# Two-layer graph attention with top-2 mixture-of-experts feed-forward blocks

A Trainium2 kernel in raw Bass, and a series of changes to it. Each change is traced through the code, then its result is given.

The kernel runs two layers over 64 token tiles held in `X`: graph attention in eight groups of eight tiles, then a second normalisation, routing and expert feed-forward with two experts per token. TensorE projects, scores, transposes and multiplies into eight PSUM banks, ScalarE evacuates, scales and exponentiates, VectorE does statistics, softmax, ELU sums and the split of tokens into two half-precision parts, and GpSimd prepares masks, low parts of weights and indirect transfers. Between the phases `normalise` writes token blocks to a four-place ring `y32`, from which an eight-place ring `y16` is filled for the transposes. Semaphore pairs, one semaphore per layer, order the engines; those that the four compute engines raise start with a credit of `AHEAD` = 16, so `at(n)` asks for n pieces of work.

## The inputs

The reference program's inputs, by name, type and shape:

~~~text
x: float32 [128, 64, 256]
adj: int32 [128, 64, 64]
L0_gnn_W: float32 [256, 256]
L0_gnn_a: float32 [512, 1]
L0_ffn_router_w: float32 [8, 256]
L0_ffn_w1: float32 [8, 256, 256]
L0_ffn_b1: float32 [8, 256]
L0_ffn_w2: float32 [8, 256, 256]
L0_ffn_b2: float32 [8, 256]
L1_gnn_W: float32 [256, 256]
L1_gnn_a: float32 [512, 1]
L1_ffn_Wg: float32 [256, 8]
L1_ffn_bg: float32 [8]
L1_ffn_bias: float32 [8]
L1_ffn_W1: float32 [8, 256, 512]
L1_ffn_b1: float32 [8, 512]
L1_ffn_W2: float32 [8, 512, 256]
L1_ffn_b2: float32 [8, 256]
~~~

## The kernel

This version passes the check below. Parts that the changes do not touch are left out, as marked.

~~~python
import concourse.bass as bass
from concourse import mybir
from contextlib import ExitStack
F32 = mybir.dt.float32
F16 = mybir.dt.float16
BF16 = mybir.dt.bfloat16
I16 = mybir.dt.int16
I32 = mybir.dt.int32
U32 = mybir.dt.uint32
U8 = mybir.dt.uint8
ALU = mybir.AluOpType
ACT = mybir.ActivationFunctionType
AX = mybir.AxisListType
P = 128
GRAPHS = 128
NODES = 64
D = 256
KC = D // P
TOKENS = GRAPHS * NODES
TILES = TOKENS // P
WA = D + 2
GT = 8
GROUPS = TILES // GT
E = 8
TOPK = 2
SLOT = 256
ST = SLOT // P
SLOTS = TOKENS * TOPK // SLOT + E
STILES = SLOTS * ST
SU = 4
SV = SU * ST
AHEAD_G = 12
HID = (256, 512)
NEG_BIG = -9000000000000000.0
EPS = 1e-5
LEAK = 0.2
WSCALE = 64.0
AHEAD = 16
PAIRS = TOPK * TILES
BATCH = 16
EMPTY = (127 - PAIRS // 2) * P
def at(n):
    return n + AHEAD
def build(nc, x_in, adj, W_gnn, a_gnn, router, gate_b, gate_bias, w1, b1, w2, b2, out):
    ctx = ExitStack()
    with ctx:
        def sb(name, shape, dt=F32):
            return ctx.enter_context(nc.sbuf_tensor(name, shape, dt))
        def sem(name):
            return ctx.enter_context(nc.semaphore(name))
        def sem2(name):
            return [ctx.enter_context(nc.semaphore(f"{name}_{L}")) for L in range(2)]
        table = [nc.dram_tensor(f"split_tokens_{L}", (TOKENS, 2 * D), F16, kind="Internal").ap() for L in range(2)]
        yslots = nc.dram_tensor("expert_outputs_0", (STILES * P, D), F32, kind="Internal").ap()
        ytokens = nc.dram_tensor("expert_outputs_1", (TOPK * TOKENS + STILES * P, D), F32, kind="Internal").ap()
        X = sb("X", [P, TILES * D])
        WREG = sb("WREG", [P, E * 8 * HID[1]], F16)
# ... lines 58 to 99 left out
        def carve(n, start=None):
            if start is not None:
                used[0] = start
            a = arena[:, used[0]:used[0] + n]
            used[0] += n
            assert used[0] <= 9728
            return a
# ... lines 107 to 138 left out
        o_sb = carve(SV * D)
        bank = [ctx.enter_context(nc.psum_tensor(f"bank{k}", [P, 512], F32)) for k in range(8)]
        go = sem("go")
        pool_tick = sem("pool_tick")
        const_pool = sem("const_pool")
        const_ready = sem("const_ready")
        gnn_in = sem2("gnn_in")
        small_in = sem("small_in")
        b2_in = sem("b2_in")
        setup_dve = sem("setup_dve")
        setup_mm = sem("setup_mm")
        x_loaded = [sem(f"x_loaded_{k}") for k in range(4)]
        adj_loaded, out_stored = [sem(f"adj_loaded_{k}") for k in range(2)], sem("out_stored")
        weights_loaded = [sem2(f"weights_loaded_{k}") for k in range(2)]
        y_stored = [sem2(f"y_stored_{k}") for k in range(4)]
        gathered = [sem(f"gathered_{k}") for k in range(SU)]
        stored = [sem(f"stored_{k}") for k in range(SU)]
        y_gathered = [sem(f"y_gathered_{k}") for k in range(4)]
        scattered = [sem(f"scattered_{k}") for k in range(SV)]
        c_loaded = [sem(f"c_loaded_{k}") for k in range(4)]
        own = sem("dve_own")
        tables_ready, mask_ready, pool_diag, scaled, split_done, x_plus_y = by_pool = [sem2(n) for n in (
            "tables_ready", "mask_ready", "pool_diag", "scaled", "split_done", "x_plus_y")]
        xT_mm, Wh_mm, E_mm, PT_mm, H_mm, yT_mm, logit_mm, rank_mm, inv_mm, T_mm, h_mm, o_mm = by_pe = [sem2(n) for n in (
            "xT_mm", "Wh_mm", "E_mm", "PT_mm", "H_mm", "yT_mm", "logit_mm", "rank_mm", "inv_mm", "T_mm", "h_mm", "o_mm")]
        (act_diag, exp_done, PT_ev, Wh_ev, elu_exp, xT_ev, y_ready, sd_ready, high_ready, e2_ready, h_act) = by_act = [sem2(n) for n in (
            "act_diag", "exp_done", "PT_ev", "Wh_ev", "elu_exp", "xT_ev", "y_ready", "sd_ready",
            "high_ready", "e2_ready", "h_act")]
        (combined, var_ready, rstd_ready, sm_ready, norm_ready, relu_added, x_done, rs2_ready, hi_ready, yT_ev, yl_ready, gap_ready,
         msum_ready, hot_ready, slots_ready, T_ev, h_split, o_ev) = by_dve = [sem2(n) for n in (
            "combined", "var_ready", "rstd_ready", "sm_ready", "norm_ready", "relu_added", "x_done", "rs2_ready", "hi_ready",
            "yT_ev", "yl_ready", "gap_ready", "msum_ready", "hot_ready", "slots_ready", "T_ev", "h_split", "o_ev")]
        def credit(eng, sems):
            for pair in sems:
                for s in pair:
                    eng.sem_inc(s, AHEAD)
        def loop_wait(eng, s, value):
            eng.wait_ge(s, value)
            eng.wait_ge(go, 1)
        def used_before(L, i):
            return L > 0 or not isinstance(i, int) or i > 0
        class Chain:
            def __init__(self, eng, s):
                self.eng, self.s, self.n, self.base = eng, s, 0, 0
            def mark(self, ins):
                ins.then_inc(self.s, 1)
                self.n += 1
                return self.n
            def wait(self, n=None):
                loop_wait(self.eng, self.s, self.base + (self.n if n is None else n))
            def enter(self, i, per_turn):
                self.base, self.start, self.per = i * per_turn, self.n, per_turn
            def leave(self, turns):
                assert self.n - self.start == self.per, (self.n - self.start, self.per)
                self.base, self.n = 0, self.start + self.per * turns
# ... lines 194 to 197 left out
        TURNS = SLOTS // SU
        def cut(a, start, n):
            return a[:, start:start + n] if isinstance(start, int) else a[:, bass.ds(start, n)]
        def cut3(a, start, n):
            return a[:, start:start + n, :] if isinstance(start, int) else a[:, bass.ds(start, n), :]
        def xs(t, n=1):
            return cut(X, t * D, n * D)
        def one(name, t, n=1):
            return cut(cols, names.index(name) * TILES + t, n)
        def bc(a, n):
            return a.rearrange("p (m one) -> p m one", one=1).to_broadcast([P, a.shape[1], n])
        def rows(a, n):
            return a.rearrange("p (one m) -> p one m", one=1).to_broadcast([P, n, a.shape[1]])
        def w1_at(L, e, hl, kc, fc):
            return cut(WREG, e + ((hl * KC + kc) * HID[L] + fc * P), P)
        def w2_at(L, e, hl, fc):
            return cut(WREG, e + (4 * HID[L] + (hl * (HID[L] // P) + fc) * D), D)
        def weight_parts(L, e, k):
            n = 2 * HID[L]
            return (stage_w[:, n * k:n * (k + 1)],) + tuple(cut(WREG, e * (4 * n) + (2 * k + h) * n, n) for h in range(2))
        slot_regs = {}
        def of_slots(eng, table, i, n, per):
            if (eng, table.name) not in slot_regs:
                slot_regs[eng, table.name] = [eng.alloc_register(f"{table.name}_{k}") for k in range(SU + 2)]
            eng.reg_load(slot_regs[eng, table.name][:n], cut(table, i * SU, n))
            return [eng.snap(r, min_val=0, max_val=(E - 1) * per) for r in slot_regs[eng, table.name][:n]]
# ... lines 224 to 227 left out
            def load(i, h):
                for k in range(TOPK):
                    sp.dma_start(comb[:, (8 * h + 4 * k) * D:(8 * h + 4 * k + 4) * D].rearrange("p (t d) -> p t d", d=D),
                                 cut3(ytokens[0:TOPK * TOKENS, :].rearrange("(t p) d -> p t d", p=P), i * (4 * n) + (4 * h + TILES * k), 4)
                                 ).then_inc(c_loaded[h], 16)
            def store(t):
                sp.dma_start(cut3(out_dram, t, 4), xs(t, 4).rearrange("p (t d) -> p t d", d=D)).then_inc(out_stored, 16)
# ... lines 235 to 245 left out
        def combine(dve, ch, L):
            V = nc.vector
            marks = {}
            n = 4
            def add(k, i, h):
                for v in range(4):
                    t = i * (4 * n) + 4 * h + v
                    o = (8 * h + 4 * k + v) * D
                    ins = V.scalar_tensor_tensor(xs(t), comb[:, o:o + D], one(f"w{k + 1}", t), xs(t), ALU.mult, ALU.add)
                    if k == 1:
                        ins.then_inc(combined[L], 1)
                if k == 0:
                    marks[h] = ch.mark(ins)
            with dve.Fori(0, TILES // (4 * n)) as i:
                ch.enter(i, n)
                for h in range(n):
                    loop_wait(dve, c_loaded[h], i * 32 + 32)
                    add(0, i, h)
                    ch.wait(marks[h])
                    add(1, i, h)
            ch.leave(TILES // (4 * n))
        def wg(L, c, start, n):
            o = (L * KC + c) * WA + start
            return wg_sb[:, o:o + n]
        def s_of(g, j):
            return Wh[g % 2].rearrange("p (t c) -> p t c", c=WA)[:, :, D + j:D + j + 1].rearrange("p t one -> p (t one)")
        @block.sync
        def _(sp):
            sp.sem_inc(go, 1)
            for L in range(2):
                for h in range(4):
                    sp.sem_inc(y_stored[h][L], 16)
            def load_gnn(L):
                for c in range(KC):
                    sp.dma_start(wg(L, c, 0, D), W_gnn[L][c * P:(c + 1) * P, :]).then_inc(gnn_in[L], 16)
                sp.dma_start(a_rows[:, L * 2 * D:(L + 1) * 2 * D],
                             a_gnn[L].rearrange("f one -> one f").to_broadcast([P, 2 * D])).then_inc(gnn_in[L], 16)
            def load_x(c):
                if c >= 4:
                    sp.wait_ge(x_loaded[c % 4], 16 * (c // 4))
                sp.dma_start(xs(4 * c, 4).rearrange("p (t d) -> p t d", d=D),
                             xt_dram[:, 4 * c:4 * c + 4, :]).then_inc(x_loaded[c % 4], 16)
            def load_adj(g):
                if g >= 2:
                    sp.wait_ge(mask_ready[0], at(g - 1))
                sp.dma_start(adj_sb[g % 2].rearrange("p (t j) -> p t j", t=GT),
                             adj_dram[:, g * GT:(g + 1) * GT, :]).then_inc(adj_loaded[g % 2], 16)
# ... lines 293 to 300 left out
            with nc.allow_non_contiguous_dma(reason="vectors onto partitions"):
                for L in range(2):
                    base = L * E * HID[0] // P
                    sp.dma_start(b1T[:, base:base + E * HID[L] // P].rearrange("p (e c) -> p e c", e=E),
                                 b1[L].rearrange("e (c p) -> p e c", p=P)).then_inc(small_in, 16)
            sp.dma_start(rt_rows[:], router[0]).then_inc(small_in, 16)
            sp.dma_start(rt_sb[:, KC * E:2 * KC * E].rearrange("p (k n) -> p k n", k=KC),
                         router[1].rearrange("(k p) n -> p k n", p=P)).then_inc(small_in, 16)
            for k, v in enumerate((gate_b, gate_bias)):
                sp.dma_start(gb_bc[:, k * E:(k + 1) * E],
                             v.rearrange("(one e) -> one e", one=1).to_broadcast([P, E])).then_inc(small_in, 16)
            for L in range(2):
                F = HID[L]
                def load_weights(e, k):
                    n = F // P if k else KC
                    src = w2[L].rearrange("e (k p) n -> p (e k) n", p=P) if k else w1[L].rearrange("e (k p) f -> p (e k) f", p=P)
                    sp.wait_ge(split_done[L], at(2 * e + k - 1))
                    sp.dma_start(stage_w[:, 2 * F * k:2 * F * (k + 1)].rearrange("p (k f) -> p k f", k=n),
                                 cut3(src, e * n, n)).then_inc(weights_loaded[k][L], 16)
# ... lines 320 to 345 left out
        def _(pool):
            credit(pool, by_pool)
            n = 0
            def step(ins):
                nonlocal n
                n += 1
                ins.then_inc(const_pool, 1)
                pool.wait_ge(const_pool, n)
# ... lines 354 to 372 left out
            for L in range(2):
                F = HID[L]
# ... lines 375 to 383 left out
                def no_edges(g):
                    pool.wait_ge(adj_loaded[g % 2], 16 * (g // 2) + 16)
                    nc.gpsimd.tensor_scalar(no_edge[:, g * 512:(g + 1) * 512], adj_sb[g % 2], 0, None, ALU.is_le).then_inc(mask_ready[L], 1)
                def diagonal(g):
                    pool.wait_ge(Wh_ev[L], at(GT * g + GT))
                    pool.wait_ge(E_mm[L], at(g))
                    nc.gpsimd.tensor_tensor(diag.rearrange("p (t j) -> p t j", t=GT), rows(stacked_id[:], GT),
                                            bc(s_of(g, 1), NODES), ALU.mult).then_inc(pool_diag[L], 1)
# ... lines 392 to 401 left out
                def low_part(e, k):
                    stage, hi, lo = weight_parts(L, e, k)
                    pool.wait_ge(high_ready[L], at(e * 2 + k + 1))
                    nc.gpsimd.tensor_tensor(lo, stage, hi, ALU.subtract).then_inc(split_done[L], 1)
                if L == 0:
                    no_edges(0)
# ... lines 408 to 415 left out
                else:
                    for u in range(SU):
                        pool.wait_ge(stored[u], 16 * TURNS)
                    for g in range(GROUPS):
                        gather_outputs(g)
                        if g >= 2:
                            low_part((g - 2) // 2, g % 2)
                    for g in range(GROUPS - 2, GROUPS):
                        low_part(g // 2, g % 2)
                if L == 0:
                    with pool.Fori(0, TILES // 8) as i:
                        for q in range(4):
                            loop_wait(pool, y_ready[L], at(i * 4 + q + 1))
                            nc.gpsimd.tensor_tensor(xs(i * 8 + 2 * q, 2), xs(i * 8 + 2 * q, 2), y32[:, 2 * q * D:2 * (q + 1) * D],
                                                    ALU.add).then_inc(x_plus_y[L], 1)
                with pool.Fori(E // 2, E) as e:
                    for k in range(2):
                        stage, hi, lo = weight_parts(L, e, k)
                        loop_wait(pool, high_ready[L], at((e - (0 if L else E // 2)) * 2 + k + 1))
                        nc.gpsimd.tensor_tensor(lo, stage, hi, ALU.subtract).then_inc(split_done[L], 1)
                pool.wait_ge(gap_ready[L], at(1))
                for t_, n in ((lanes, P), (blocks, STILES)):
                    nc.gpsimd.iota(t_.rearrange("p (l t) -> p l t", t=BATCH), pattern=[[1, n], [0, BATCH]], base=0, channel_multiplier=0,
                                   allow_small_or_imprecise_dtypes=True).then_inc(tables_ready[L], 1)
                for h in range(4):
                    pool.wait_ge(y_stored[h][L], 16 + 16 * (TILES // 16))
                pool.wait_ge(slots_ready[L], at(1))
                def gather(t):
                    u = t % SV
                    if u % ST == 0 and t >= SV:
                        pool.wait_ge(T_mm[L], at(t // ST - SU + 1))
                    nc.gpsimd.indirect_dma_start(
                        out=gat[:, u * 512:(u + 1) * 512], out_offset=None, in_=table[L],
                        in_offset=bass.IndirectOffsetOnAxis(ap=gather_row[:, t:t + 1], axis=0)).then_inc(gathered[u // ST], 16)
                def scatter(t):
                    u = t % SV
                    if u % ST == 0:
                        pool.wait_ge(o_ev[L], at(t // ST + 1))
                    nc.gpsimd.indirect_dma_start(
                        out=ytokens, out_offset=bass.IndirectOffsetOnAxis(ap=scatter_row[:, t:t + 1], axis=0),
                        in_=o_sb[:, u * D:(u + 1) * D], in_offset=None).then_inc(scattered[u], 16)
                for t in range(AHEAD_G):
                    gather(t)
# ... lines 459 to 463 left out
        @block.tensor
        def _(pe):
            credit(pe, by_pe)
            mm = nc.tensor.matmul
            pe.wait_ge(const_ready, 1)
            for L in range(2):
                pe.wait_ge(gnn_in[L], 48)
                for c in range(KC):
                    last = mm(bank[5 + L][:, 0:D], ones32[:], wg(L, c, 0, D), start=c == 0, stop=c == KC - 1)
                last.then_inc(setup_mm, 1)
            def turn_x(L, n, q):
                if L == 0:
                    c = 2 * n + q // 2
                    pe.wait_ge(x_loaded[c % 4], 16 * (c // 4) + 16)
                else:
                    pe.wait_ge(combined[0], at(GT * n + 2 * q + 2))
                pe.wait_ge(xT_ev[L], at(4 * n + q - 1))
                for a in range(2):
                    for c in range(KC):
                        last = nc.tensor.transpose(bank[q % 2][:, (2 * a + c) * P:(2 * a + c + 1) * P],
                                                   xs(n * GT + 2 * q + a)[:, c * P:(c + 1) * P], ident[:])
                last.then_inc(xT_mm[L], 1)
            def project(L, n, q):
                pe.wait_ge(xT_ev[L], at(4 * n + q + 1))
                for a in range(2):
                    t = GT * n + 2 * q + a
                    pe.wait_ge(Wh_ev[L], at(t - 1))
                    for c in range(KC):
                        b = (q % 2) * 512 + (2 * a + c) * P
                        last = mm(bank[2 + t % 2][:, 0:WA], xT[:, b:b + P], wg(L, c, 0, WA), start=c == 0, stop=c == KC - 1)
                    last.then_inc(Wh_mm[L], 1)
            def edges(L, n):
                pe.wait_ge((act_diag if L else pool_diag)[L], at(n + 1))
                pe.wait_ge(sm_ready[L], at(n))
                mm(bank[4][:], same_graph[:], diag, start=True, stop=False)
                mm(bank[4][:].rearrange("p (t j) -> p t j", t=GT), ident[:], bc(s1_up if L else s_of(n, 0), NODES),
                   start=False, stop=True).then_inc(E_mm[L], 1)
            def turn_probs(L, g):
                pe.wait_ge(norm_ready[L], at(g + 1))
                pe.wait_ge(PT_ev[L], at(g))
                for t in range(GT):
                    for r in range(2):
                        pr = slice(r * NODES, (r + 1) * NODES)
                        last = mm(bank[5][pr, t * NODES:(t + 1) * NODES], scores[pr, t * NODES:(t + 1) * NODES],
                                  ident[pr, pr], start=True, stop=True)
                last.then_inc(PT_mm[L], 1)
            def attend(L, g, q):
                pe.wait_ge(PT_ev[L], at(g + 1))
                pe.wait_ge(relu_added[L], at(4 * g + q - 1))
                for a in range(2):
                    j = 2 * q + a
                    last = mm(bank[6 + q % 2][:, a * D:(a + 1) * D], probsT[:, j * P:(j + 1) * P],
                              Wh[g % 2][:, j * WA:j * WA + D], start=True, stop=True)
                last.then_inc(H_mm[L], 1)
            for L in range(2):
                F = HID[L]
                FC = F // P
                pe.wait_ge(setup_dve, L + 1)
                turn_x(L, 0, 0)
                turn_x(L, 0, 1)
# ... lines 524 to 530 left out
                for g in range(GROUPS):
                    n = g + 1
                    if n < GROUPS:
                        turn_x(L, n, 0)
                        turn_x(L, n, 1)
                        project(L, n, 0)
                        turn_x(L, n, 2)
                        project(L, n, 1)
                        turn_x(L, n, 3)
                    turn_probs(L, g)
                    if L == 0 and g == 5:
                        pe.wait_ge(small_in, 16 * 6)
                        pe.wait_ge(sm_ready[L], at(g + 1))
                        for c in range(KC):
                            last = nc.tensor.transpose(bank[4][:, c * E:(c + 1) * E], rt_rows[:, c * P:(c + 1) * P], ident[0:E, 0:E])
                        last.then_inc(setup_mm, 1)
                    if n < GROUPS:
                        project(L, n, 2)
                    attend(L, g, 0)
                    if n < GROUPS:
                        project(L, n, 3)
                    attend(L, g, 1)
                    attend(L, g, 2)
                    if L == 0 and g == 5:
                        pe.wait_ge(setup_dve, 3)
                    if n < GROUPS:
                        edges(L, n)
                    attend(L, g, 3)
                def turn_tokens(i, q):
                    pe.wait_ge(yl_ready[L], at(i * 8 + q + 1))
                    loop_wait(pe, yT_ev[L], at(i * 8 + q - 1))
                    for j in range(8):
                        last = nc.tensor.transpose(bank[q % 2][:, j * (P // 2):(j + 1) * (P // 2)].bitcast(F16),
                                                   y16[:, (8 * q + j) * P:(8 * q + j + 1) * P], ident16[:])
                    last.then_inc(yT_mm[L], 1)
                def logits(i, q):
                    p = i * 8 + q - 1
                    loop_wait(pe, yT_ev[L], at(p + 1))
                    for a in range(2):
                        for yh, kc in ((0, 0), (1, 0), (1, 1), (0, 1)):
                            n = E if yh else 2 * E
                            b = ((q - 1) % 2 * 8 + 4 * a + yh * KC + kc) * P
                            last = mm(cut(bank[6 + a], p * 2 * E, n), yT[:, b:b + P],
                                      rt16[:, (L * KC + kc) * 2 * E:(L * KC + kc) * 2 * E + n],
                                      start=(yh, kc) == (0, 0), stop=(yh, kc) == (0, 1))
                    last.then_inc(logit_mm[L], 1)
                for q in range(8):
                    turn_tokens(0, q)
# ... lines 579 to 584 left out
                logits(TILES // 16, 0)
                pe.wait_ge(yT_ev[L], at(TILES // 2))
                pe.wait_ge(msum_ready[L], at(1))
                mm(bank[0][:], before16[:], msum[:, 0:512], start=True, stop=True)
# ... lines 589 to 647 left out
        def _(act):
            credit(act, by_act)
            A = nc.scalar.activation
            def copy_xT(L, n, q):
                act.wait_ge(xT_mm[L], at(4 * n + q + 1))
                act.wait_ge(Wh_mm[L], at(GT * n + 2 * q - 2))
                A(xT[:, (q % 2) * 512:(q % 2 + 1) * 512], bank[q % 2][:], ACT.Copy).then_inc(xT_ev[L], 1)
            def scale_rows(L, n, j):
                t = GT * n + j
                if j == 0:
                    act.wait_ge(rstd_ready[L], at(n + 1))
                    act.wait_ge(H_mm[L], at(4 * n - 4))
                act.wait_ge(Wh_mm[L], at(t + 1))
                A(Wh[n % 2][:, j * WA:(j + 1) * WA], bank[2 + t % 2][:, 0:WA], ACT.Identity,
                  scale=one("rstd", t), bias=minus_one[:]).then_inc(Wh_ev[L], 1)
            def diagonal(L, n):
                act.wait_ge(Wh_ev[L], at(GT * n + GT))
                act.wait_ge(E_mm[L], at(n))
                for j in range(GT):
                    A(diag[:, j * NODES:(j + 1) * NODES], stacked_id[:], ACT.Identity, scale=s_of(n, 1)[:, j:j + 1])
                A(s1_up, s_of(n, 0), ACT.Identity, bias=plus_two[:]).then_inc(act_diag[L], 1)
            def deviation(L, n):
                act.wait_ge(var_ready[L], at(n + 1))
                A(one("sd", n * GT, GT), one("var", n * GT, GT), ACT.Sqrt, bias=eps_col[:]).then_inc(sd_ready[L], 1)
            def exponent(L, g):
                act.wait_ge(sm_ready[L], at(g + 1))
                A(scores, scores, ACT.Exp).then_inc(exp_done[L], 1)
            def copy_probs(L, g):
                act.wait_ge(PT_mm[L], at(g + 1))
                act.wait_ge(H_mm[L], at(4 * g))
                for r in range(2):
                    pr = slice(r * NODES, (r + 1) * NODES)
                    ins = A(probsT.rearrange("p (t c) -> p t c", t=GT)[pr, :, r * NODES:(r + 1) * NODES],
                            bank[5][pr, :].rearrange("p (t j) -> p t j", t=GT), ACT.Copy)
                ins.then_inc(PT_ev[L], 1)
            def exp_of_rows(L, g, q):
                act.wait_ge(H_mm[L], at(4 * g + q + 1))
                act.wait_ge(x_done[L], at(4 * g + q - 1))
                A(elu_e[q % 2], bank[6 + q % 2][:], ACT.Exp, bias=plus_one[:]).then_inc(elu_exp[L], 1)
            def high_part(L, e, k):
                stage, hi, _ = weight_parts(L, e, k)
                act.wait_ge(weights_loaded[k][L], e * 16 + 16)
                A(hi, stage, ACT.Copy, scale=WSCALE)
                A(stage, stage, ACT.Copy, scale=WSCALE).then_inc(high_ready[L], 1)
            for L in range(2):
                F = HID[L]
                FC = F // P
# ... lines 695 to 708 left out
                for g in range(GROUPS):
# ... lines 710 to 715 left out
                    if n < GROUPS:
                        scale_rows(L, n, 1)
                        copy_xT(L, n, 2)
                        scale_rows(L, n, 2)
                        scale_rows(L, n, 3)
                        copy_xT(L, n, 3)
                    copy_probs(L, g)
                    if n < GROUPS:
                        scale_rows(L, n, 4)
                        scale_rows(L, n, 5)
                    exp_of_rows(L, g, 0)
                    if n < GROUPS:
                        scale_rows(L, n, 6)
                        scale_rows(L, n, 7)
                    exp_of_rows(L, g, 1)
                    if n < GROUPS and L == 1:
                        diagonal(L, n)
                    exp_of_rows(L, g, 2)
                    exp_of_rows(L, g, 3)
                    if g + 2 < GROUPS:
                        deviation(L, g + 2)
                    if L == 1:
                        high_part(L, g // 2, g % 2)
                act.wait_ge(var_ready[L], at(GROUPS + 1))
                A(col["sd"], col["var"], ACT.Sqrt, bias=eps_col[:]).then_inc(sd_ready[L], 1)
                act.wait_ge(rs2_ready[L], at(1))
                def normalise(i, q):
                    p = i * 4 + q
                    loop_wait(act, yl_ready[L], at(p - 3))
                    if L == 0:
                        loop_wait(act, x_plus_y[L], at(p - 3))
                    for a in range(2):
                        t = 2 * p + a
                        b = (2 * q + a) * D
                        ins = A(y32[:, b:b + D], xs(t), ACT.Identity, scale=one("rs2", t), bias=one("nm2", t))
                    ins.then_inc(y_ready[L], 1)
                with act.Fori(0, TILES // 8) as i:
                    for q in range(4):
                        normalise(i, q)
                with act.Fori(E // 2, E) as e:
                    for k in range(2):
                        stage, hi, _ = weight_parts(L, e, k)
                        loop_wait(act, weights_loaded[k][L], e * 16 + 16)
                        A(hi, stage, ACT.Copy, scale=WSCALE)
                        A(stage, stage, ACT.Copy, scale=WSCALE).then_inc(high_ready[L], 1)
                act.wait_ge(gap_ready[L], at(1))
                A(col["ta"], col["tb"], ACT.Exp).then_inc(e2_ready[L], 1)
                def activate(s, u, e):
                    loop_wait(act, h_mm[L], at(s + 1))
                    loop_wait(act, h_split[L], at(s - 1))
                    base = L * E * HID[0] // P
                    for fc in range(FC):
                        h0 = ((u % 2) * 4 + fc) * SLOT
                        ins = A(hid[:, h0:h0 + SLOT], bank[2 + 2 * (u % 2) + fc // 2][:, (fc % 2) * SLOT:(fc % 2 + 1) * SLOT],
                                ACT.Gelu if L == 0 else ACT.Relu, bias=cut(b1T, e * FC + (base + fc), 1), scale=1.0 / WSCALE)
                    ins.then_inc(h_act[L], 1)
                def experts(i, more):
                    es = of_slots(act, slot_expert, i, SU + (2 if more else 0), 1)
                    for u in range(SU):
                        if more or u + 2 < SU:
                            activate(i * SU + u + 2, u + 2, es[u + 2])
                act.wait_ge(slots_ready[L], at(1))
                first = of_slots(act, slot_expert, 0, 2, 1)
                for s in range(2):
# ... lines 780 to 784 left out
        def _(dve):
            credit(dve, by_dve)
            V = nc.vector
            ch = Chain(dve, own)
            tt, stt, ts = V.tensor_tensor, V.scalar_tensor_tensor, V.tensor_scalar
            stats3 = stats[:].rearrange("p (t s) -> p t s", s=6)
            def st(k):
                return stats3[:, :, k:k + 1].rearrange("p t one -> p (t one)")
            dve.wait_ge(const_ready, 1)
            def router_setup():
                dve.wait_ge(setup_mm, 3)
                ch.mark(V.tensor_copy(rt_sb[:, 0:KC * E], bank[4][:, 0:KC * E]))
                ch.wait()
                ch.mark(ts(rt_sb[:], rt_sb[:], WSCALE, None, ALU.mult))
                ch.wait()
                rt3 = rt_sb[:].rearrange("p (c e) -> p c e", e=E)
                rt16_3 = rt16[:].rearrange("p (c e) -> p c e", e=2 * E)
                ch.mark(V.tensor_copy(rt16_3[:, :, 0:E], rt3))
                ch.wait()
                tt(rt16_3[:, :, E:2 * E], rt3, rt16_3[:, :, 0:E], ALU.subtract).then_inc(setup_dve, 1)
            for L in range(2):
                dve.wait_ge(setup_mm, L + 1)
                for c in range(KC):
                    ch.mark(stt(wg(L, c, 0, D), bank[5 + L][:, 0:D], -1.0 / D, wg(L, c, 0, D), ALU.mult, ALU.add))
# ... lines 809 to 815 left out
            def mean_var(L):
                ch.mark(tt(col["ta"], st(1), st(4), ALU.add))
                ch.mark(tt(col["tb"], st(1), st(4), ALU.subtract))
                ch.mark(tt(col["tc"], st(2), st(5), ALU.add))
                ch.wait()
                ch.mark(ts(col["mean"], col["ta"], 0.5, None, ALU.mult))
                ch.mark(stt(col["td"], col["tb"], 0.25, col["tb"], ALU.mult, ALU.mult))
                ch.wait()
                stt(col["var"], col["tc"], 1.0 / D, col["td"], ALU.mult, ALU.add).then_inc(var_ready[L], 1)
            def rstd_of(L, n, r, m):
                dve.wait_ge(sd_ready[L], at(n))
                ch.mark(V.reciprocal(col[r], col["sd"]))
                ch.wait()
                ch.mark(stt(col[m], col["mean"], -1.0, col[r], ALU.mult, ALU.mult))
                ch.wait()
            def bn(t):
                ch.mark(V.bn_stats(stats[:, t * 6:(t + 1) * 6], xs(t)))
            def add_outputs(g, h):
                t0 = g * GT + 4 * h
                dve.wait_ge(y_gathered[t0 // 4 % 4], 128 * (g // 2 + 1))
                for k in range(TOPK):
                    for t in range(t0, t0 + 4):
                        o = (TOPK * (t % (2 * GT)) + k) * D
                        ins = stt(xs(t), ring0[:, o:o + D], one(f"w{k + 1}", t), xs(t), ALU.mult, ALU.add)
                        if k:
                            ins.then_inc(combined[0], 1)
                    if k == 0:
                        ch.mark(ins)
                        ch.wait()
            def first_norm(L, g):
                for h in range(2):
                    if L == 1:
                        add_outputs(g, h)
                    for t in range(g * GT + 4 * h, g * GT + 4 * h + 4):
                        if L == 0:
                            c = t // 4
                            dve.wait_ge(x_loaded[c % 4], 16 * (c // 4) + 16)
                        else:
                            dve.wait_ge(combined[0], at(t + 1))
                        bn(t)
                ch.wait()
                b, c, d = (one(n, g * GT, GT) for n in ("tb", "tc", "td"))
                ch.mark(tt(b, cut(st(1), g * GT, GT), cut(st(4), g * GT, GT), ALU.subtract))
                ch.mark(tt(c, cut(st(2), g * GT, GT), cut(st(5), g * GT, GT), ALU.add))
                ch.wait()
                ch.mark(stt(d, b, 0.25, b, ALU.mult, ALU.mult))
                ch.wait()
                stt(one("var", g * GT, GT), c, 1.0 / D, d, ALU.mult, ALU.add).then_inc(var_ready[L], 1)
            def first_rstd(L, g):
                dve.wait_ge(sd_ready[L], at(g + 1))
                V.reciprocal(one("rstd", g * GT, GT), one("sd", g * GT, GT)).then_inc(rstd_ready[L], 1)
            def soft(L, g):
                dve.wait_ge(E_mm[L], at(g + 1))
                dve.wait_ge(PT_mm[L], at(g))
                if L == 0:
                    dve.wait_ge(mask_ready[0], at(g + 1))
                ch.mark(stt(scores, no_edge[:, g * 512:(g + 1) * 512], NEG_BIG, bank[4][:], ALU.mult, ALU.add))
                ch.wait()
                if L == 1:
                    ch.mark(stt(scores, scores, LEAK, scores, ALU.mult, ALU.max))
                    ch.wait()
                s3 = scores.rearrange("p (t j) -> p t j", t=GT)
                ch.mark(V.tensor_reduce(row_max, s3, AX.X, ALU.max))
                ch.wait()
                tt(s3, s3, bc(row_max, NODES), ALU.subtract).then_inc(sm_ready[L], 1)
            def normalise_probs(L, g):
                s3 = scores.rearrange("p (t j) -> p t j", t=GT)
                dve.wait_ge(exp_done[L], at(g + 1))
                ch.mark(V.tensor_reduce(row_sum, s3, AX.X, ALU.add))
                ch.wait()
                ch.mark(V.reciprocal(rinv, row_sum))
                ch.wait()
                tt(s3, s3, bc(rinv, NODES), ALU.mult).then_inc(norm_ready[L], 1)
            def add_relu(L, g, q):
                t = g * GT + 2 * q
                dve.wait_ge(elu_exp[L], at(4 * g + q + 1))
                stt(xs(t, 2), bank[6 + q % 2][:], -1.0, xs(t, 2), ALU.max, ALU.add).then_inc(relu_added[L], 1)
            def add_exp(L, g, q):
                t = g * GT + 2 * q
                dve.wait_ge(elu_exp[L], at(4 * g + q + 1))
                dve.wait_ge(relu_added[L], at(4 * g + q + 1))
                stt(xs(t, 2), elu_e[q % 2], 1.0, xs(t, 2), ALU.min, ALU.add).then_inc(x_done[L], 1)
            def second_stats(L, g):
                dve.wait_ge(x_done[L], at(4 * g + 4))
                for t in range(g * GT, (g + 1) * GT):
                    bn(t)
            for L in range(2):
                F = HID[L]
                FC = F // P
                ch.mark(V.memset(probsT, 0.0))
                first_norm(L, 0)
                first_rstd(L, 0)
                first_norm(L, 1)
                for g in range(GROUPS):
                    soft(L, g)
                    if g:
                        add_relu(L, g - 1, 3)
                    if g + 1 < GROUPS:
                        first_rstd(L, g + 1)
                    if g:
                        add_exp(L, g - 1, 2)
                    normalise_probs(L, g)
                    if g:
                        add_exp(L, g - 1, 3)
                    if g:
                        second_stats(L, g - 1)
                    if g + 2 < GROUPS:
                        first_norm(L, g + 2)
                    if L == 0 and g == 5:
                        router_setup()
                    add_relu(L, g, 0)
                    add_relu(L, g, 1)
                    add_exp(L, g, 0)
                    add_relu(L, g, 2)
                    add_exp(L, g, 1)
                add_relu(L, GROUPS - 1, 3)
                add_exp(L, GROUPS - 1, 2)
                add_exp(L, GROUPS - 1, 3)
                second_stats(L, GROUPS - 1)
                ch.wait()
                mean_var(L)
                rstd_of(L, GROUPS + 1, "rs2", "nm2")
                V.memset(ex[:], 0.0).then_inc(rs2_ready[L], 1)
                y16_4 = y16.rearrange("p (t c) -> p t c", c=2 * D)
                y32_4 = y32.rearrange("p (t d) -> p t d", d=D)
                def cut_tokens(i, q, first):
                    p = i * 8 + q
                    w, v = (q - 1) % 8, (q - 2) % 2
                    if not (isinstance(p, int) and p >= TILES // 2):
                        if q % 2 == 0:
                            loop_wait(dve, y_stored[q // 2][L], 16 + i * 16)
                        loop_wait(dve, yT_mm[L], at(p - 7))
                        loop_wait(dve, y_ready[L], at(p + 1))
                        V.tensor_copy(y16_4[:, 2 * q:2 * q + 2, 0:D], y32_4[:, 2 * (q % 4):2 * (q % 4) + 2, :]).then_inc(hi_ready[L], 1)
                    if not (first and q < 1) and not (isinstance(p, int) and p > TILES // 2):
                        loop_wait(dve, hi_ready[L], at(p))
                        tt(y16_4[:, 2 * w:2 * w + 2, D:2 * D], y32_4[:, 2 * (w % 4):2 * (w % 4) + 2, :],
                           y16_4[:, 2 * w:2 * w + 2, 0:D], ALU.subtract).then_inc(yl_ready[L], 1)
                    if not (first and q < 2):
                        loop_wait(dve, yT_mm[L], at(p - 1))
                        loop_wait(dve, logit_mm[L], at(p - 3))
                        V.tensor_copy(yT[:, v * 1024:(v + 1) * 1024], bank[v][:].bitcast(F16)).then_inc(yT_ev[L], 1)
                for q in range(8):
                    cut_tokens(0, q, True)
                with dve.Fori(1, TILES // 16) as i:
                    for q in range(8):
                        cut_tokens(i, q, False)
                for q in range(2):
                    cut_tokens(TILES // 16, q, False)
                dve.wait_ge(logit_mm[L], at(TILES // 2))
                dve.wait_ge(yl_ready[L], at(TILES // 2))
                dve.wait_ge(yT_ev[L], at(TILES // 2))
                if L == 0:
                    dve.wait_ge(x_plus_y[L], at(TILES // 2))
                for h in range(4):
                    dve.wait_ge(y_stored[h][L], 16 + 16 * (TILES // 16))
                te = lambda a: a.rearrange("p (t e) -> p t e", e=E)
                et = lambda a: a.rearrange("p (e t) -> p e t", e=E)
                by_pair = lambda a_, j: a_.rearrange("p (t x) -> p t x", x=2 * E)[:, :, j * E:(j + 1) * E]
                for a in range(2):
# ... lines 976 to 1083 left out
                def copy_T(s, u):
                    loop_wait(dve, T_mm[L], at(s + 1))
                    loop_wait(dve, h_mm[L], at(s - 1))
                    V.tensor_copy(tT[:, (u % 2) * 4 * SLOT:(u % 2 + 1) * 4 * SLOT], bank[u % 2][:].bitcast(F16)).then_inc(T_ev[L], 1)
# ... lines 1088 to 1126 left out
_INS = ["x", "adj", "L0_gnn_W", "L0_gnn_a", "L0_ffn_router_w", "L0_ffn_w1", "L0_ffn_b1", "L0_ffn_w2", "L0_ffn_b2",
        "L1_gnn_W", "L1_gnn_a", "L1_ffn_Wg", "L1_ffn_bg", "L1_ffn_bias", "L1_ffn_W1", "L1_ffn_b1", "L1_ffn_W2", "L1_ffn_b2"]
def kernel(**inputs):
# ... lines 1130 to 1135 left out
    for name in _INS:
        a = _np.ascontiguousarray(inputs[name])
        arrays[f"in_{name}"] = a
        t[name] = nc.dram_tensor(f"in_{name}", a.shape, _mybir.dt.from_np(a.dtype), kind="ExternalInput").ap()
    out = nc.dram_tensor("out_0", (GRAPHS, NODES, D), F32, kind="ExternalOutput").ap()
# ... lines 1141 to 1147 left out
~~~

## The check

Each version is built for the chip and then run in the instruction-level simulator with its race detector on. The run must end, and the outputs must be finite and agree with the reference within bounds. A version can fail by a data race (a PSUM bank conflict among them), a semaphore race, a deadlock, NaN or inf, wrong values, a read of memory that it has not written, or a refusal by the build. The simulator fills memory that was never written with NaN and refuses most reads of bytes that still belong to an earlier tile.

## Change 1, to the kernel above

~~~diff
--- before.py
+++ after.py
@@ -760,6 +760,12 @@
                         A(stage, stage, ACT.Copy, scale=WSCALE).then_inc(high_ready[L], 1)
                 act.wait_ge(gap_ready[L], at(1))
                 A(col["ta"], col["tb"], ACT.Exp).then_inc(e2_ready[L], 1)
+                if L == 0:
+                    with act.Fori(0, TILES // 8) as i:
+                        for v in range(8):
+                            t = i * 8 + v
+                            ins = A(xs(t), xs(t), ACT.Identity, scale=one("rstd", t), bias=one("nm2", t))
+                        ins.then_inc(x_plus_y[L], 1)
                 def activate(s, u, e):
                     loop_wait(act, h_mm[L], at(s + 1))
                     loop_wait(act, h_split[L], at(s - 1))
@@ -910,10 +916,9 @@
                     soft(L, g)
                     if g:
                         add_relu(L, g - 1, 3)
+                        add_exp(L, g - 1, 2)
                     if g + 1 < GROUPS:
                         first_rstd(L, g + 1)
-                    if g:
-                        add_exp(L, g - 1, 2)
                     normalise_probs(L, g)
                     if g:
                         add_exp(L, g - 1, 3)
~~~

The change adds a layer-0 ScalarE loop that rescales `xs(t)` in place by `rstd` and `nm2` and increments `x_plus_y`, keeps GpSimd's add, and moves `add_exp(L, g - 1, 2)` before `first_rstd`. Two things are to be checked: whether `X` ends layer 0 holding the residual plus its normalised value exactly once, and whether layer 1's accesses of `X` are ordered after the new loop's writes.

GpSimd's loop is kept: its 32 adds of `y32` into `xs(i * 8 + 2 * q, 2)` already bring `X` to x + y, where `normalise` made y = `rs2`·x + `nm2`. The new loop then covers 8 × 8 = 64 tiles, all of `X`, with `scale=one("rstd", t), bias=one("nm2", t)`. In layer 0 `first_rstd` writes `rstd`, from the deviation of the layer's input, and `rstd_of` writes `nm2` as minus the mean times `rs2`.

With the add first, a tile ends as `rstd`·(x + y) + `nm2`. With the rescale first, it ends as `rstd`·x + `nm2` + y. Neither is x + y: the residual is scaled by an unrelated factor and `nm2` enters twice.

Layer 1 first touches `X` in `add_outputs`, which waits for `y_gathered`. GpSimd gathers those outputs after `stored[u]`, and they come from `activate`, which ScalarE issues behind the new loop. So layer 1 adds expert outputs to the rescaled tiles, and moving `add_exp` changes no value. The final output is finite but wrong.

Verdict: it gives wrong values.

Result: the version gave wrong values.

~~~text
output 0 (128, 64, 256): relative error 6.823e-02 (under 2e-2 is asked for); farthest at (105, 23, 204): 9.714056015014648 for 11.047798156738281
~~~

## Change 2, to the kernel above

~~~diff
--- before.py
+++ after.py
@@ -157,17 +157,17 @@
         scattered = [sem(f"scattered_{k}") for k in range(SV)]
         c_loaded = [sem(f"c_loaded_{k}") for k in range(4)]
         own = sem("dve_own")
-        tables_ready, mask_ready, pool_diag, scaled, split_done, x_plus_y = by_pool = [sem2(n) for n in (
-            "tables_ready", "mask_ready", "pool_diag", "scaled", "split_done", "x_plus_y")]
+        tables_ready, mask_ready, pool_diag, scaled, split_done, yl_ready = by_pool = [sem2(n) for n in (
+            "tables_ready", "mask_ready", "pool_diag", "scaled", "split_done", "yl_ready")]
         xT_mm, Wh_mm, E_mm, PT_mm, H_mm, yT_mm, logit_mm, rank_mm, inv_mm, T_mm, h_mm, o_mm = by_pe = [sem2(n) for n in (
             "xT_mm", "Wh_mm", "E_mm", "PT_mm", "H_mm", "yT_mm", "logit_mm", "rank_mm", "inv_mm", "T_mm", "h_mm", "o_mm")]
-        (act_diag, exp_done, PT_ev, Wh_ev, elu_exp, xT_ev, y_ready, sd_ready, high_ready, e2_ready, h_act) = by_act = [sem2(n) for n in (
+        (act_diag, exp_done, PT_ev, Wh_ev, elu_exp, xT_ev, y_ready, sd_ready, high_ready, e2_ready, h_act, x_plus_y) = by_act = [sem2(n) for n in (
             "act_diag", "exp_done", "PT_ev", "Wh_ev", "elu_exp", "xT_ev", "y_ready", "sd_ready",
-            "high_ready", "e2_ready", "h_act")]
-        (combined, var_ready, rstd_ready, sm_ready, norm_ready, relu_added, x_done, rs2_ready, hi_ready, yT_ev, yl_ready, gap_ready,
+            "high_ready", "e2_ready", "h_act", "x_plus_y")]
+        (combined, var_ready, rstd_ready, sm_ready, norm_ready, relu_added, x_done, rs2_ready, hi_ready, yT_ev, gap_ready,
          msum_ready, hot_ready, slots_ready, T_ev, h_split, o_ev) = by_dve = [sem2(n) for n in (
             "combined", "var_ready", "rstd_ready", "sm_ready", "norm_ready", "relu_added", "x_done", "rs2_ready", "hi_ready",
-            "yT_ev", "yl_ready", "gap_ready", "msum_ready", "hot_ready", "slots_ready", "T_ev", "h_split", "o_ev")]
+            "yT_ev", "gap_ready", "msum_ready", "hot_ready", "slots_ready", "T_ev", "h_split", "o_ev")]
         def credit(eng, sems):
             for pair in sems:
                 for s in pair:
~~~

The change moves `yl_ready` from the `by_dve` list to `by_pool` and `x_plus_y` from `by_pool` to `by_act`, so other engines give their `AHEAD` credits. Two things are to be checked: whether each reordered tuple still binds every name to its own semaphore pair, and whether waits of the form `at(n)` on `yl_ready` and `x_plus_y` still imply `n` increments by the engines doing the work.

`by_pool` has six targets and six strings, with `yl_ready` sixth on both sides. `by_act` has twelve and twelve, with `x_plus_y` last on both. `by_dve` has seventeen and seventeen, `yl_ready` removed on both sides between `yT_ev` and `gap_ready`. Every name therefore still binds the pair created under its own string.

`credit` adds 16 once per semaphore, and `credit(pool, by_pool)` and `credit(act, by_act)` stand at the top of their blocks, ahead of any wait. The work stays put: VectorE raises `yl_ready` 7 times in the first eight `cut_tokens`, 24 times in the loop and once in the tail, 32 in all; GpSimd raises `x_plus_y[0]` 8 × 4 = 32 times.

A wait for `at(n)` needs credit plus work of n + 16. The credit contributes 0 or 16, never more, so passing requires n pieces of work whichever engine gives it. For n ≤ 0, as in `at(p - 3)` with p ≤ 3, no work is required and the credit alone suffices. The largest waits, `at(TILES // 2)` = 48, are met by 16 + 32.

Verdict: it passes the check.

Result: the version passed the check.

## Change 3, on top of change 2

~~~diff
--- before.py
+++ after.py
@@ -422,12 +422,13 @@
                             low_part((g - 2) // 2, g % 2)
                     for g in range(GROUPS - 2, GROUPS):
                         low_part(g // 2, g % 2)
-                if L == 0:
-                    with pool.Fori(0, TILES // 8) as i:
-                        for q in range(4):
-                            loop_wait(pool, y_ready[L], at(i * 4 + q + 1))
-                            nc.gpsimd.tensor_tensor(xs(i * 8 + 2 * q, 2), xs(i * 8 + 2 * q, 2), y32[:, 2 * q * D:2 * (q + 1) * D],
-                                                    ALU.add).then_inc(x_plus_y[L], 1)
+                y16_4 = y16.rearrange("p (t c) -> p t c", c=2 * D)
+                y32_4 = y32.rearrange("p (t d) -> p t d", d=D)
+                with pool.Fori(0, TILES // 16) as i:
+                    for q in range(8):
+                        loop_wait(pool, hi_ready[L], at(i * 8 + q + 1))
+                        nc.gpsimd.tensor_tensor(y16_4[:, 2 * q:2 * q + 2, D:2 * D], y32_4[:, 2 * (q % 4):2 * (q % 4) + 2, :],
+                                                y16_4[:, 2 * q:2 * q + 2, 0:D], ALU.subtract).then_inc(yl_ready[L], 1)
                 with pool.Fori(E // 2, E) as e:
                     for k in range(2):
                         stage, hi, lo = weight_parts(L, e, k)
@@ -742,8 +743,6 @@
                 def normalise(i, q):
                     p = i * 4 + q
                     loop_wait(act, yl_ready[L], at(p - 3))
-                    if L == 0:
-                        loop_wait(act, x_plus_y[L], at(p - 3))
                     for a in range(2):
                         t = 2 * p + a
                         b = (2 * q + a) * D
@@ -760,6 +759,12 @@
                         A(stage, stage, ACT.Copy, scale=WSCALE).then_inc(high_ready[L], 1)
                 act.wait_ge(gap_ready[L], at(1))
                 A(col["ta"], col["tb"], ACT.Exp).then_inc(e2_ready[L], 1)
+                if L == 0:
+                    with act.Fori(0, TILES // 8) as i:
+                        for v in range(8):
+                            t = i * 8 + v
+                            ins = A(xs(t), xs(t), ACT.Identity, scale=one("rstd", t), bias=one("nm2", t))
+                        ins.then_inc(x_plus_y[L], 1)
                 def activate(s, u, e):
                     loop_wait(act, h_mm[L], at(s + 1))
                     loop_wait(act, h_split[L], at(s - 1))
@@ -832,6 +837,7 @@
                 ch.mark(V.bn_stats(stats[:, t * 6:(t + 1) * 6], xs(t)))
             def add_outputs(g, h):
                 t0 = g * GT + 4 * h
+                dve.wait_ge(x_plus_y[0], at(TILES // 8))
                 dve.wait_ge(y_gathered[t0 // 4 % 4], 128 * (g // 2 + 1))
                 for k in range(TOPK):
                     for t in range(t0, t0 + 4):
@@ -935,22 +941,21 @@
                 ch.wait()
                 mean_var(L)
                 rstd_of(L, GROUPS + 1, "rs2", "nm2")
+                if L == 0:
+                    ch.mark(ts(col["rstd"], col["rs2"], 1.0, None, ALU.add))
+                    ch.wait()
                 V.memset(ex[:], 0.0).then_inc(rs2_ready[L], 1)
                 y16_4 = y16.rearrange("p (t c) -> p t c", c=2 * D)
                 y32_4 = y32.rearrange("p (t d) -> p t d", d=D)
                 def cut_tokens(i, q, first):
                     p = i * 8 + q
-                    w, v = (q - 1) % 8, (q - 2) % 2
+                    v = (q - 2) % 2
                     if not (isinstance(p, int) and p >= TILES // 2):
                         if q % 2 == 0:
                             loop_wait(dve, y_stored[q // 2][L], 16 + i * 16)
                         loop_wait(dve, yT_mm[L], at(p - 7))
                         loop_wait(dve, y_ready[L], at(p + 1))
                         V.tensor_copy(y16_4[:, 2 * q:2 * q + 2, 0:D], y32_4[:, 2 * (q % 4):2 * (q % 4) + 2, :]).then_inc(hi_ready[L], 1)
-                    if not (first and q < 1) and not (isinstance(p, int) and p > TILES // 2):
-                        loop_wait(dve, hi_ready[L], at(p))
-                        tt(y16_4[:, 2 * w:2 * w + 2, D:2 * D], y32_4[:, 2 * (w % 4):2 * (w % 4) + 2, :],
-                           y16_4[:, 2 * w:2 * w + 2, 0:D], ALU.subtract).then_inc(yl_ready[L], 1)
                     if not (first and q < 2):
                         loop_wait(dve, yT_mm[L], at(p - 1))
                         loop_wait(dve, logit_mm[L], at(p - 3))
@@ -965,8 +970,6 @@
                 dve.wait_ge(logit_mm[L], at(TILES // 2))
                 dve.wait_ge(yl_ready[L], at(TILES // 2))
                 dve.wait_ge(yT_ev[L], at(TILES // 2))
-                if L == 0:
-                    dve.wait_ge(x_plus_y[L], at(TILES // 2))
                 for h in range(4):
                     dve.wait_ge(y_stored[h][L], 16 + 16 * (TILES // 16))
                 te = lambda a: a.rearrange("p (t e) -> p t e", e=E)
~~~

The change moves the low-half subtraction into `y16` from VectorE to GpSimd, and replaces GpSimd's residual add by a ScalarE rescale of `X` using `rstd` set to `rs2` plus one. Two things are to be checked: whether the rescale of `X` finishes before layer 1 touches `X` or rewrites `rstd`, and whether GpSimd's reads of `y32` and `y16` finish before those blocks are overwritten.

VectorE sets `rstd` to `rs2` + 1 after `sd_ready` at `GROUPS + 1`, which ScalarE raises behind its last `scale_rows`, and before `rs2_ready`, which ScalarE awaits. The rescale gives x + `rs2`·x + `nm2`. It raises `x_plus_y[0]` on the last activation of each eight: 16 + 8 = 24. `add_outputs` waits for `at(TILES // 8)` = 24 before touching `X`; ScalarE's queue is strict FIFO, as the Trainium skill's "PSUM — Partial Sum Buffer" states, so all 64 tiles are written. `turn_x` in layer 1 waits for `combined[0]`, raised by `add_outputs`, and `first_rstd(1, 0)` follows `first_norm(1, 0)`.

GpSimd raises `yl_ready` for a block after reading its `y32` and high half. `normalise` refills place p % 4 after `at(p - 3)`, which covers block p - 4. That subtraction waited for `hi_ready`, so VectorE's copy has read the block too.

`cut_tokens` refills a `y16` place after `yT_mm` at `at(p - 7)`; PE transposes block p - 8 only after its `yl_ready`. GpSimd's 4 × 8 = 32 increments plus 16 meet VectorE's final wait of 48.

Verdict: it passes the check.

Result: the version passed the check.

## Change 4, to the kernel above

~~~diff
--- before.py
+++ after.py
@@ -142,7 +142,7 @@
         pool_tick = sem("pool_tick")
         const_pool = sem("const_pool")
         const_ready = sem("const_ready")
-        gnn_in = sem2("gnn_in")
+        gnn_in = sem("gnn_in")
         small_in = sem("small_in")
         b2_in = sem("b2_in")
         setup_dve = sem("setup_dve")
@@ -277,9 +277,9 @@
                     sp.sem_inc(y_stored[h][L], 16)
             def load_gnn(L):
                 for c in range(KC):
-                    sp.dma_start(wg(L, c, 0, D), W_gnn[L][c * P:(c + 1) * P, :]).then_inc(gnn_in[L], 16)
+                    sp.dma_start(wg(L, c, 0, D), W_gnn[L][c * P:(c + 1) * P, :]).then_inc(gnn_in, 16)
                 sp.dma_start(a_rows[:, L * 2 * D:(L + 1) * 2 * D],
-                             a_gnn[L].rearrange("f one -> one f").to_broadcast([P, 2 * D])).then_inc(gnn_in[L], 16)
+                             a_gnn[L].rearrange("f one -> one f").to_broadcast([P, 2 * D])).then_inc(gnn_in, 16)
             def load_x(c):
                 if c >= 4:
                     sp.wait_ge(x_loaded[c % 4], 16 * (c // 4))
@@ -467,7 +467,7 @@
             mm = nc.tensor.matmul
             pe.wait_ge(const_ready, 1)
             for L in range(2):
-                pe.wait_ge(gnn_in[L], 48)
+                pe.wait_ge(gnn_in, 48 * (L + 1))
                 for c in range(KC):
                     last = mm(bank[5 + L][:, 0:D], ones32[:], wg(L, c, 0, D), start=c == 0, stop=c == KC - 1)
                 last.then_inc(setup_mm, 1)
@@ -510,6 +510,7 @@
             def attend(L, g, q):
                 pe.wait_ge(PT_ev[L], at(g + 1))
                 pe.wait_ge(relu_added[L], at(4 * g + q - 1))
+                pe.wait_ge(elu_exp[L], at(4 * g + q - 1))
                 for a in range(2):
                     j = 2 * q + a
                     last = mm(bank[6 + q % 2][:, a * D:(a + 1) * D], probsT[:, j * P:(j + 1) * P],
@@ -537,25 +538,20 @@
                         turn_x(L, n, 2)
                         project(L, n, 1)
                         turn_x(L, n, 3)
+                        project(L, n, 2)
                     turn_probs(L, g)
-                    if L == 0 and g == 5:
-                        pe.wait_ge(small_in, 16 * 6)
-                        pe.wait_ge(sm_ready[L], at(g + 1))
-                        for c in range(KC):
-                            last = nc.tensor.transpose(bank[4][:, c * E:(c + 1) * E], rt_rows[:, c * P:(c + 1) * P], ident[0:E, 0:E])
-                        last.then_inc(setup_mm, 1)
-                    if n < GROUPS:
-                        project(L, n, 2)
-                    attend(L, g, 0)
                     if n < GROUPS:
                         project(L, n, 3)
-                    attend(L, g, 1)
-                    attend(L, g, 2)
-                    if L == 0 and g == 5:
-                        pe.wait_ge(setup_dve, 3)
+                    for q in range(4):
+                        attend(L, g, q)
                     if n < GROUPS:
                         edges(L, n)
-                    attend(L, g, 3)
+                    if L == 0 and g == 4:
+                        pe.wait_ge(small_in, 16 * 6)
+                        for c in range(KC):
+                            last = nc.tensor.transpose(bank[2][:, 384 + c * E:384 + (c + 1) * E], rt_rows[:, c * P:(c + 1) * P], ident[0:E, 0:E])
+                        last.then_inc(setup_mm, 1)
+                pe.wait_ge(setup_dve, 3)
                 def turn_tokens(i, q):
                     pe.wait_ge(yl_ready[L], at(i * 8 + q + 1))
                     loop_wait(pe, yT_ev[L], at(i * 8 + q - 1))
@@ -719,19 +715,16 @@
                         scale_rows(L, n, 2)
                         scale_rows(L, n, 3)
                         copy_xT(L, n, 3)
-                    copy_probs(L, g)
-                    if n < GROUPS:
                         scale_rows(L, n, 4)
                         scale_rows(L, n, 5)
-                    exp_of_rows(L, g, 0)
+                    copy_probs(L, g)
                     if n < GROUPS:
                         scale_rows(L, n, 6)
                         scale_rows(L, n, 7)
-                    exp_of_rows(L, g, 1)
-                    if n < GROUPS and L == 1:
-                        diagonal(L, n)
-                    exp_of_rows(L, g, 2)
-                    exp_of_rows(L, g, 3)
+                        if L == 1:
+                            diagonal(L, n)
+                    for q in range(4):
+                        exp_of_rows(L, g, q)
                     if g + 2 < GROUPS:
                         deviation(L, g + 2)
                     if L == 1:
@@ -793,7 +786,7 @@
             dve.wait_ge(const_ready, 1)
             def router_setup():
                 dve.wait_ge(setup_mm, 3)
-                ch.mark(V.tensor_copy(rt_sb[:, 0:KC * E], bank[4][:, 0:KC * E]))
+                ch.mark(V.tensor_copy(rt_sb[:, 0:KC * E], bank[2][:, 384:384 + KC * E]))
                 ch.wait()
                 ch.mark(ts(rt_sb[:], rt_sb[:], WSCALE, None, ALU.mult))
                 ch.wait()
@@ -888,7 +881,7 @@
                 tt(s3, s3, bc(rinv, NODES), ALU.mult).then_inc(norm_ready[L], 1)
             def add_relu(L, g, q):
                 t = g * GT + 2 * q
-                dve.wait_ge(elu_exp[L], at(4 * g + q + 1))
+                dve.wait_ge(H_mm[L], at(4 * g + q + 1))
                 stt(xs(t, 2), bank[6 + q % 2][:], -1.0, xs(t, 2), ALU.max, ALU.add).then_inc(relu_added[L], 1)
             def add_exp(L, g, q):
                 t = g * GT + 2 * q
@@ -908,15 +901,11 @@
                 first_norm(L, 1)
                 for g in range(GROUPS):
                     soft(L, g)
-                    if g:
-                        add_relu(L, g - 1, 3)
                     if g + 1 < GROUPS:
                         first_rstd(L, g + 1)
                     if g:
-                        add_exp(L, g - 1, 2)
+                        add_exp(L, g - 1, 3)
                     normalise_probs(L, g)
-                    if g:
-                        add_exp(L, g - 1, 3)
                     if g:
                         second_stats(L, g - 1)
                     if g + 2 < GROUPS:
@@ -928,8 +917,8 @@
                     add_exp(L, g, 0)
                     add_relu(L, g, 2)
                     add_exp(L, g, 1)
-                add_relu(L, GROUPS - 1, 3)
-                add_exp(L, GROUPS - 1, 2)
+                    add_relu(L, g, 3)
+                    add_exp(L, g, 2)
                 add_exp(L, GROUPS - 1, 3)
                 second_stats(L, GROUPS - 1)
                 ch.wait()
~~~

The change merges `gnn_in` into one semaphore, moves the router transpose to `bank[2]`, reorders `project`, `attend`, `scale_rows` and `exp_of_rows`, and makes `add_relu` wait on `H_mm`. Two things are to be checked: whether `gnn_in` at 48 proves that all layer-0 loads have landed, and whether the router columns in `bank[2]` stay intact and free of conflicting accesses until `router_setup` copies them.

`load_gnn` issues three DMAs per layer, each adding 16: 48 per layer and 96 in all, now on one `gnn_in`. PE's first such wait is for 48, with `L` = 0. `load_gnn` holds no wait, so layer 1's transfers can be in flight beside layer 0's. The Trainium skill's "DMA: Bandwidth & Descriptors" states that each DMA's engines post their +1 independently, and that transfers sharing a semaphore fill each other's count.

Forty increments from layer 0 and eight from layer 1 make 48 while part of layer 0 is still missing. PE may then multiply `ones32` by parts of `wg(0, c, 0, D)` that have not landed. The wait can be met by either set, on a chip too: a semaphore race.

In `bank[2]`, `project` fills columns 0 to 257 and the router uses 384 to 399, so the data stay. But `project(L, 6, 3)` writes that bank unordered against `router_setup`'s copy, since PE awaits `setup_dve` at 3 only after the groups. The skill's "PSUM — Partial Sum Buffer" makes that a collision even at disjoint columns. This second fault comes later; the `gnn_in` wait is the second in PE's stream.

Verdict: it fails with a semaphore race.

Result: the version failed with a semaphore race.

~~~text
SemaphoreRace: PE (I-2893) waits for semaphore $104 gnn_in >= 48, which can be met by SP (I-61) (incremented it to 16), SP (I-62) (incremented it to 32), SP (I-63) (incremented it to 48) and also by SP (I-68) (incremented it to 64), SP (I-69) (incremented it to 80), SP (I-70) (incremented it to 96): on hardware the wait may pass after either.
~~~

## Change 5, to the kernel above

~~~diff
--- before.py
+++ after.py
@@ -910,10 +910,9 @@
                     soft(L, g)
                     if g:
                         add_relu(L, g - 1, 3)
+                        add_exp(L, g - 1, 2)
                     if g + 1 < GROUPS:
                         first_rstd(L, g + 1)
-                    if g:
-                        add_exp(L, g - 1, 2)
                     normalise_probs(L, g)
                     if g:
                         add_exp(L, g - 1, 3)
~~~

The change moves VectorE's `add_exp(L, g - 1, 2)` from after `first_rstd(L, g + 1)` to directly after `add_relu(L, g - 1, 3)`. Two things are to be checked: whether the `elu_exp` and `relu_added` counts it waits for can be reached without the `rstd_ready` increment that now follows, and whether `x_done` still rises in the order in which `exp_of_rows` reuses `elu_e`.

`add_exp(L, g - 1, 2)` waits for `elu_exp` and `relu_added`, each at `at(4 * (g - 1) + 3)`. The line now directly above it, `add_relu(L, g - 1, 3)`, has already made VectorE wait for `elu_exp` at `at(4 * (g - 1) + 4)`, one higher. The third `relu_added` of group g - 1 comes from `add_relu(L, g - 1, 2)`, which VectorE issued in the previous iteration. Both counts therefore arrive from work in front of this point, and neither needs the `rstd_ready` that `first_rstd(L, g + 1)` now raises behind it. The two swapped steps share no bytes: one writes `rstd` columns from `sd`, the other updates `xs` of group g - 1 from `elu_e[0]`.

`x_done` is raised in the order (g - 1, 0), (g - 1, 1), (g - 1, 2), (g - 1, 3), and only then (g, 0), because `add_exp(L, g - 1, 3)` still follows `normalise_probs`. `exp_of_rows(L, g, q)` waits for `at(4 * g + q - 1)`, which covers every block through the one two places back, the last reader of `elu_e[q % 2]`. Each count still names the same block.

Verdict: it passes the check.

Result: the version passed the check.

## Change 6, on top of change 5

~~~diff
--- before.py
+++ after.py
@@ -742,8 +742,6 @@
                 def normalise(i, q):
                     p = i * 4 + q
                     loop_wait(act, yl_ready[L], at(p - 3))
-                    if L == 0:
-                        loop_wait(act, x_plus_y[L], at(p - 3))
                     for a in range(2):
                         t = 2 * p + a
                         b = (2 * q + a) * D
~~~

The change removes the layer-0 wait on `x_plus_y` from `normalise`, leaving its wait on `yl_ready` as the only one before it writes `y32`. Two things are to be checked: whether GpSimd's add has finished reading a block of `y32` before `normalise` overwrites it, and whether the `yl_ready` count covers both of VectorE's reads of that block in `cut_tokens`.

`y32` has four places, and block p goes to place p % 4. In layer 0 it has two reading engines: VectorE in `cut_tokens`, and GpSimd, whose add into `X` reads `y32[:, 2 * q * D:2 * (q + 1) * D]` after `y_ready` and raises `x_plus_y`. At p = 4, `normalise(1, 0)` writes the columns of block 0 again. Its remaining wait is `yl_ready` at `at(1)` = 17, which VectorE alone raises.

The order that breaks is this. Block 0 is written and `y_ready` reaches 17. VectorE copies and subtracts it, and `yl_ready` reaches 17. ScalarE then overwrites the block while GpSimd's add of block 0 has not finished reading. No wait on ScalarE's path counts that add, and VectorE's wait for `x_plus_y[L]` stands after all of `cut_tokens`. The read and the write of `arena` race; on a chip, `X` would gain part of block 4's values in block 0.

The `yl_ready` count does cover VectorE's two reads: the subtraction waits for `hi_ready` from the copy of its block, so `at(p - 3)` proves both done through block p - 4. GpSimd's read alone is exposed.

Verdict: it fails with a data race.

Result: the version failed with a data race.

~~~text
RaceCondition: Single-core race (core 0)
WRITE(arena) without proper synchronization with prior op READ(arena) which is Pool instruction #68, but this WRITE is only synchronized with Pool instructions through #64.
Prior Instruction I-791 :  PL TensorTensor out=[dt.float32@X_set:R[Pool_tmp_798][[16384, 128], [1, 512]]] in=[dt.float32@X_set:R[Pool_tmp_798][[16384, 128], [1, 512]], dt.float32@arena_set:[[9728, 128], [1, 512]]] op=AluOpType.add  update:S[x_plus_y_0]++1
Current Instruction I-8627 : ACT Activation out=[dt.float32@arena_set:[[9728, 128], [1, 256]]] in=[dt.float32@X_set:R[Activation_tmp_8613][[16384, 128], [1, 256]], dt.float32@cols_set:R[Activation_tmp_8619][[1408, 128], [1, 1]], dt.float32@cols_set:R[Activation_tmp_8625][[1408, 128], [1, 1]], 0] func=ActivationFunctionType.Identity 
~~~

## Change 7, on top of change 5

~~~diff
--- before.py
+++ after.py
@@ -908,14 +908,11 @@
                 first_norm(L, 1)
                 for g in range(GROUPS):
                     soft(L, g)
-                    if g:
-                        add_relu(L, g - 1, 3)
-                        add_exp(L, g - 1, 2)
                     if g + 1 < GROUPS:
                         first_rstd(L, g + 1)
-                    normalise_probs(L, g)
                     if g:
                         add_exp(L, g - 1, 3)
+                    normalise_probs(L, g)
                     if g:
                         second_stats(L, g - 1)
                     if g + 2 < GROUPS:
@@ -927,8 +924,8 @@
                     add_exp(L, g, 0)
                     add_relu(L, g, 2)
                     add_exp(L, g, 1)
-                add_relu(L, GROUPS - 1, 3)
-                add_exp(L, GROUPS - 1, 2)
+                    add_relu(L, g, 3)
+                    add_exp(L, g, 2)
                 add_exp(L, GROUPS - 1, 3)
                 second_stats(L, GROUPS - 1)
                 ch.wait()
~~~

The change moves `add_relu` for block 3 and `add_exp` for block 2 into their own group's iteration, and puts `add_exp(L, g - 1, 3)` before `normalise_probs`. Two things are to be checked: whether `elu_exp` can reach `at(4 * g + 4)` while VectorE waits, given that `edges(L, n)` precedes `attend(L, g, 3)`, and whether `x_done` counts still match the `elu_e` halves that `exp_of_rows` reuses.

`add_relu(L, g, 3)` waits for `elu_exp` at `at(4 * g + 4)`, raised by `exp_of_rows(L, g, 3)` after `attend(L, g, 3)`, which PE issues behind `edges(L, g + 1)`. `edges` needs `sm_ready` at `at(g + 1)`, from `soft(L, g)`, and a diagonal built from scaled rows, which need `rstd_ready` at `at(g + 2)`, from `first_rstd(L, g + 1)`. Both open VectorE's iteration. `attend` needs `relu_added` at `at(4 * g + 2)`, from `add_relu(L, g, 1)`, and `exp_of_rows` needs `x_done` at `at(4 * g + 2)`, from `add_exp(L, g, 1)`. At g = 5 `router_setup` also stands earlier. Everything VectorE owes is in front of its wait, so no circle forms.

`add_exp(L, g - 1, 3)` needs `elu_exp` at `at(4 * g)`, which `add_relu(L, g - 1, 3)` already awaited, so `normalise_probs` is not held.

`x_done` rises for blocks 0, 1, 2 of group g, then 3 in the next iteration before that group's block 0. `exp_of_rows(L, g + 1, 0)` waits for `at(4 * g + 3)`, the reader of `elu_e[0]`, and block 1 for `at(4 * g + 4)`, the reader of `elu_e[1]`. `second_stats` follows the fourth count.

Verdict: it passes the check.

Result: the version passed the check.
